# A change to a kernel

A Trainium2 kernel in raw Bass. Each change is traced through the code before it is run; then its result is given, and at the end why.

## The inputs

From the reference program:

~~~python
kernel_name = 'mk_gnn_preln_d1_gnn_r8_884bc8'
~~~

The reference program's inputs, by name, type and shape:

~~~text
x: float32 [12500, 128]
src: int32 [400000]
dst: int32 [400000]
edge_attr_32: float32 [400000, 32]
edge_weight1: float32 [400000, 1]
node_vec1: float32 [12500, 1]
L0_gnn_w_src: float32 [128, 128]
L0_gnn_b_src: float32 [128]
L0_gnn_w_dst: float32 [128, 128]
L0_gnn_fc_w1: float32 [32, 64]
L0_gnn_fc_b1: float32 [64]
L0_gnn_fc_w2: float32 [64, 64]
L0_gnn_fc_b2: float32 [64]
L0_gnn_fc_w3: float32 [64, 128]
L0_gnn_fc_b3: float32 [128]
L0_gnn_w_sep: float32 [128, 256]
L0_gnn_b_sep: float32 [256]
L0_gnn_alpha_dot: float32 [1, 8, 16]
L0_gnn_w_proj: float32 [128, 128]
L0_gnn_b_proj: float32 [128]
~~~

## The kernel

This version passes the check below. Parts that the changes do not touch are left out, as marked.

~~~python
import concourse.bass as bass
from concourse import mybir
from contextlib import ExitStack
P = 128
N, E, C = 12500, 400000, 128
RAD, FC = 32, 64
H, AH = 8, 16
NB = -(-N // P)
CE = 2 * P
TE = 2 * CE
SUB = TE // P
NT = -(-E // CE)
G = 16
LAG = 28
NI = -(-(NT + NB - 1) // (2 * G)) * 2 * G
# ... lines 16 to 19 left out
NK = NI // P
# ... lines 21 to 24 left out
AW = H * HV
EC = E // P
BIG = 1e30
PARTS = 2
# ... lines 29 to 32 left out
def need(eng, sem, count):
    if isinstance(count, int) and count <= 0:
        return
    eng.wait_ge(sem, count)
def drive(eng, body, total, unroll):
    last = total // unroll - 1
# ... lines 39 to 45 left out
def stream(eng, step, last=NG + 2):
# ... lines 47 to 49 left out
def gnn_kernel(nc, x, src, dst, edge_attr, edge_weight, w_src, b_src, w_dst, fc_w1, fc_b1, fc_w2, fc_b2,
# ... lines 51 to 55 left out
    def sb(name, shape, dt=f32):
        return ctx.enter_context(nc.sbuf_tensor(name, shape, dt))
    def dram(name, shape, dt=f32):
        return nc.dram_tensor(name, shape, dt, kind="Internal").ap()
# ... lines 60 to 71 left out
    attrs_by_low = dram("attrs_by_low", (E, RAD))
    attrs = dram("attrs", (NQ * TE, RAD))
    attr_t_sorted = dram("attr_t_sorted", (NQ * 2, 2 * RAD, P))
    idx_rows = dram("idx_rows", (2 * NG, P, 2 * G), i32)
    rel_rows = dram("rel_rows", (NI, CE), bf16)
    ea_rows = dram("ea_rows", (NI, CE))
# ... lines 78 to 81 left out
    sums = dram("sums", (NI, P, AW))
    with ctx:
        ident = sb("ident", [P, P])
        iota_row = sb("iota_row", [P, P])
        first_node = sb("first_node", [P, 1])
        row_number = sb("row_number", [P, 1])
        keep = sb("keep", [P, NI])
        rel_tab = sb("rel_tab", [P, 2 * NI])
# ... lines 90 to 96 stand in the diff
        wv = sb("wv", [P, C])
        wproj = sb("wproj", [P, C])
        adot = sb("adot", [P, 4, 32])
        b1 = sb("b1", [P, 1])
        b2 = sb("b2", [P, 1])
        b3 = sb("b3", [P, 1])
        ba = sb("ba", [P, 1])
        bval = sb("bval", [P, H, 2, AH])
        bproj = sb("bproj", [P, C])
        score_bias = sb("score_bias", [P, 1])
        sel = sb("sel", [P, G])
        head_of = sb("head_of", [P, H])
        head_of_t = sb("head_of_t", [H, P])
        z_ps = ctx.enter_context(nc.psum_tensor("z_ps", [P, 512], f32))
        xT_ps = ctx.enter_context(nc.psum_tensor("xT_ps", [P, 512], f32))
        a_ps = ctx.enter_context(nc.psum_tensor("a_ps", [P, 512], f32))
        v_ps = ctx.enter_context(nc.psum_tensor("v_ps", [P, 512], f32))
        sc_ps = ctx.enter_context(nc.psum_tensor("sc_ps", [P, 512], f32))
        misc_ps = ctx.enter_context(nc.psum_tensor("misc_ps", [P, 512], f32))
        rad_ps = ctx.enter_context(nc.psum_tensor("rad_ps", [P, 2, 512], f32))
        PS = [v[:, :] for v in (z_ps, xT_ps, a_ps, v_ps, sc_ps, misc_ps)] + [rad_ps[:, 0], rad_ps[:, 1]]
# ... lines 118 to 124 left out
        with ExitStack() as part, nc.Block() as block:
            def tb(name, shape, dt=f32):
                return part.enter_context(nc.sbuf_tensor(name, shape, dt))
            def ts(name):
                return part.enter_context(nc.semaphore(name))
# ... lines 130 to 156 left out
            def _(pool):
                pool.memset(ident[:, :], 0.0).then_inc(s_const, 1)
# ... lines 159 to 198 left out
        with ExitStack() as part, nc.Block() as block:
            def tb(name, shape, dt=f32):
                return part.enter_context(nc.sbuf_tensor(name, shape, dt))
            def ts(name):
                return part.enter_context(nc.semaphore(name))
# ... lines 204 to 236 left out
            def _(sp):
                flag = sp.value_load(unsorted[0:1, 0:1], min_val=0, max_val=1)
                with sp.If(flag == 1):
                    for n, moving, n_digit, n_ops, free, loaded, vec, prod, (scat, go) in loops:
                        with sp.Fori(0, NS) as t:
# ... lines 242 to 248 left out
                            if moving:
                                rows = subtiles(edge_attr if n == 0 else attrs_by_low)
# ... lines 251 to 263 left out
            def _(pool):
                flag = pool.value_load(unsorted[0:1, 0:1], min_val=0, max_val=1)
                with pool.If(flag == 1):
# ... lines 267 to 270 left out
                    for n, moving, n_digit, n_ops, free, loaded, vec, prod, (scat, go) in loops:
                        if not moving:
                            continue
                        with pool.Fori(0, NS) as t:
                            for s in range(SS):
                                pool.wait_ge(vec, (t * SS + s + 1) * n_ops)
                                pool.sem_inc(go, 1)
                                at = bass.IndirectOffsetOnAxis(ap=where[:, s:s + 1], axis=0)
# ... lines 279 to 293 left out
            def _(dve):
                flag = dve.value_load(unsorted[0:1, 0:1], min_val=0, max_val=1)
                with dve.If(flag == 1):
# ... lines 297 to 302 left out
                    for n, moving, n_digit, n_ops, free, loaded, vec, prod, (scat, go) in loops:
# ... lines 304 to 312 left out
                        with dve.Fori(0, NS) as t:
                            dve.wait_ge(loaded, (t + 1) * 16 * ((3 if n == 0 else 1) + int(moving)))
                            for s in range(SS):
                                def done(ins, k):
# ... lines 317 to 357 left out
        with ExitStack() as part, nc.Block() as block:
            def tb(name, shape, dt=f32):
                return part.enter_context(nc.sbuf_tensor(name, shape, dt))
            def ts(name):
                return part.enter_context(nc.semaphore(name))
            S = 7
# ... lines 364 to 395 left out
            ea_g = tb("ea_g", [P, 2, CE])
# ... lines 397 to 421 left out
            s_out = [ts(f"rows_stored{u}") for u in range(2)]
# ... lines 423 to 429 left out
            def prepass_at(b, d):
                return (b - d) // S if b >= d and (b - d) % S == 0 and (b - d) // S < NK else None
            n_loads = 4 + 8 + 1 + 2 * H + 4
            @block.sync
            def _(sp):
                sp.dma_start(firsts[:, :], dst_s[1:NT, 0:1].rearrange("t a -> a t"),
                             allow_slow_non_contiguous=True).then_inc(s_f, 16)
                sp.wait_ge(s_wz, 1)
                loads = []
# ... lines 439 to 445 stand in the diff
                for hd in range(H):
                    loads.append((adot_in[AH * hd:AH * (hd + 1), hd:hd + 1], alpha_dot[0, hd, :].rearrange("(k a) -> k a", a=1)))
                    loads.append((ba[AH * hd:AH * (hd + 1), :], column(b_sep[2 * AH * hd:2 * AH * hd + AH])))
                loads += [(wsep[:, :, :, :].rearrange("p h t k -> p (h t k)"), w_sep), (wproj[:, :], w_proj),
                          (bval[:, :, :, :].rearrange("p h t k -> p (h t k)"), spread(b_sep, P)),
                          (bproj[:, :], spread(b_proj, P))]
                for to, frm in loads:
                    sp.dma_start(to, frm).then_inc(s_wl, 16)
                def store_nodes(b):
                    sp.wait_ge(s_src, b + 1)
# ... lines 456 to 466 stand in the diff
                    sp.dma_start(rel_rows[rows, :], rel_b[:, u]).then_inc(s_out[u], 16)
                    sp.wait_ge(s_idxd, 2 * k + 1)
                    sp.dma_start(idx_rows[8 * k:8 * (k + 1)].rearrange("g p c -> p g c"),
                                 idx_t[:, u].rearrange("p (g c) -> p g c", g=8)).then_inc(s_out[u], 16)
# ... lines 471 to 477 left out
                sp.dma_start(pen_rows[NI:NI + 1, :], pen[0:1, 0]).then_inc(s_out[0], 16)
                sp.wait_ge(s_line, 16)
                sp.wait_ge(s_word, 3)
                sp.dma_start(lines[:, :, 0:NI], per_item.unsqueeze(0)).then_inc(s_line, 16)
# ... lines 482 to 489 stand in the diff
            def _(pool):
                pool.iota(iota_w[:, :], [[1, NI]], base=0, channel_multiplier=0,
                          allow_small_or_imprecise_dtypes=True).then_inc(s_io, 1)
                pool.iota(item_number[:, :], [[P, NK]], base=0, channel_multiplier=1,
                          allow_small_or_imprecise_dtypes=True).then_inc(s_io, 1)
                def gather_rows(k):
                    u = k % 2
# ... lines 497 to 503 stand in the diff
                    pool.indirect_dma_start(drow[:, u, 0:1], None, flat(dst_s).rearrange("(e a) -> e a", a=1),
                                            bass.IndirectOffsetOnAxis(ap=prev_c[:, k:k + 1], axis=0)).then_inc(s_dg[u], 16)
                    pool.indirect_dma_start(src_g[:, u], None, src_s, at).then_inc(s_sg[u], 16)
                    pool.indirect_dma_start(ea_g[:, u], None, ea_s, at).then_inc(s_eg[u], 16)
                for k in range(NK):
                    gather_rows(k)
            @block.vector
            def _(dve):
                for t in (w1, w2, adot):
                    dve.memset(t[(slice(None),) * len(t.shape)], 0.0)
# ... lines 514 to 524 left out
                for n, (a, z) in enumerate(pieces):
                    last = dve.tensor_scalar(below[:, a:z], PS[4 + n][:, 0:z - a], first_node[:, :], None, ALU.is_lt)
                last.then_inc(s_v, 1)
# ... lines 528 to 530 left out
                dve.scalar_tensor_tensor(begun_by[:, :], first_node[:, :], 1.0 / P, begun_by[:, :], ALU.mult, ALU.add).then_inc(s_v, 1)
# ... lines 532 to 535 left out
                dve.tensor_reduce(head_of[:, :], ident[:, :].rearrange("p (a h) -> p h a", h=H), mybir.AxisListType.X, ALU.add).then_inc(s_sel, 1)
# ... lines 537 to 540 left out
                dve.tensor_copy(columns[:, :, :].rearrange("p a k -> p (a k)"), PS[3][:, 0:2 * NK]).then_inc(s_ci, 1)
                dve.wait_ge(s_ci, 1)
                dve.wait_ge(s_io, 2)
                dve.scalar_tensor_tensor(chunk_f[:, :], columns[:, 0], -1.0, item_number[:, :], ALU.mult, ALU.add).then_inc(s_ci, 1)
# ... lines 545 to 550 left out
                dve.tensor_scalar(prev_f[:, :], chunk_f[:, :], float(CE), -1.0, ALU.mult, ALU.add).then_inc(s_ci, 1)
# ... lines 552 to 563 left out
                dve.tensor_scalar(rstd[:, :], rstd[:, :], 1.0 / C, 1e-5, ALU.mult, ALU.add).then_inc(s_bn, 1)
# ... lines 565 to 569 left out
                dve.scalar_tensor_tensor(shift[:, :], mean[:, :], -0.5, rstd[:, :], ALU.mult, ALU.mult).then_inc(s_rstd, 1)
# ... lines 571 to 581 left out
                def steering(n):
                    if n == 0:
                        dve.wait_ge(s_word, 3)
                        dve.tensor_scalar(moves[:, :, 1:G], keep[0:1, :].rearrange("o (w i) -> o w i", i=G)[:, :, 1:G], -1.0, 1.0, ALU.mult, ALU.add).then_inc(s_word, 1)
                    elif n == 1:
                        dve.wait_ge(s_word, 4)
                        dve.tensor_tensor(moves[:, :, :], moves[:, :, :], weights[:, :, :], ALU.mult).then_inc(s_word, 1)
# ... lines 589 to 594 left out
                    elif n == 4:
                        dve.wait_ge(s_wl, 16 * n_loads)
                        dve.tensor_copy(wa[:, :].rearrange("p (h k) -> p h k", h=H), wsep[:, :, 0, :])
                        dve.tensor_copy(wv[:, :].rearrange("p (h k) -> p h k", h=H), wsep[:, :, 1, :])
                        for q in range(4):
                            last = dve.tensor_scalar(adot[:, q, H * q:H * (q + 1)], adot_in[:, :], 0.8, None, ALU.mult)
                        last.then_inc(s_sel, 1)
# ... lines 602 to 606 left out
                    dve.wait_ge(s_p0, b + 1)
                    dve.tensor_tensor(dst_parts[:, b % S, 1], PS[4 + b % 2][:, 0:C], dst_parts[:, b % S, 0], ALU.subtract).then_inc(s_p1, 1)
                def item_steps(k):
# ... lines 610 to 616 stand in the diff
                    dve.wait_ge(s_dg[u], 32 * (k // 2 + 1))
                    dve.tensor_scalar(rel[:, u], d, base_c[:, k:k + 1], -1.0, ALU.add, ALU.max).then_inc(s_row, 1)
                    dve.tensor_tensor(chg[:, u], d, drow[:, u, 0:CE], ALU.not_equal).then_inc(s_row, 1)
# ... lines 620 to 628 left out
                    dve.tensor_scalar(pen[:, u], chg[:, u], -BIG, None, ALU.mult)
                    dve.tensor_reduce(item_rows[:, 1, k:k + 1], chg[:, u, 1:CE], mybir.AxisListType.X, ALU.add).then_inc(s_row, 1)
                    dve.tensor_scalar(item_rows[:, 0, k:k + 1], chg[:, u, 0:1], -BIG, None, ALU.mult)
# ... lines 632 to 634 left out
                    dve.tensor_scalar(item_rows[:, 1, k:k + 1], item_rows[:, 1, k:k + 1], -BIG, None, ALU.mult).then_inc(s_row, 1)
                    dve.wait_ge(s_row, b + 8)
                    dve.tensor_scalar(mask[:, u], inside[:, u], -BIG, None, ALU.mult).then_inc(s_row, 1)
# ... lines 638 to 644 stand in the diff
                                    turned_ps[u][:, CE:2 * CE].rearrange("p (r i) -> p i r", r=2)).then_inc(s_idxd, 1)
                dve.wait_ge(s_w, 48)
                for b in range(NB):
# ... lines 648 to 658 left out
                dve.tensor_scalar(score_bias[:, :], PS[6][:, 0:1], 0.25, None, ALU.mult)
# ... lines 660 to 674 left out
            def _(act):
# ... lines 676 to 694 left out
                for b in range(NB):
# ... lines 696 to 700 left out
                    if b == 92:
                        act.wait_ge(s_table, 4)
                        act.activation(item_lines[:, :], PS[7][0:3 * NK, 0:P], ACT.Copy).then_inc(s_itc, 1)
            @block.tensor
            def _(pe):
                pe.wait_ge(s_v, 1)
                pe.wait_ge(s_f, 16)
                for n, (a, z) in enumerate(pieces):
                    last = pe.matmul(PS[4 + n][:, 0:z - a], lhsT=ones[0:1, :], rhs=firsts[:, a:z], start=True, stop=True)
                last.then_inc(s_table, 1)
                pe.wait_ge(s_v, 5)
                for n in range(2):
                    for k in range(NK):
                        last = pe.matmul(PS[3][:, NK * n + k:NK * n + k + 1], lhsT=begun[0:NB, P * k + 1 - n:P * (k + 1) + 1 - n], rhs=ones[0:NB, 0:1],
# ... lines 715 to 733 left out
                def turn(k):
# ... lines 735 to 739 left out
                    for r in range(2):
                        last = pe.transpose(turned_ps[u][:, CE + r * P:CE + (r + 1) * P], rel[:, u, r * P:(r + 1) * P], ident[:, :])
# ... lines 742 to 756 left out
                pe.wait_ge(s_idxd, 2 * NK)
                for s in range(4):
                    for q in range(4):
                        pe.matmul(PS[6][32 * s:32 * s + 32, 0:1], lhsT=adot[:, q], rhs=ba[:, :], start=(q == 0), stop=(q == 3),
                                  tile_position=(0, 32 * s))
                pe.transpose(PS[6][0:H, P:2 * P], head_of[:, :], ident[:, :]).then_inc(s_table, 1)
        node_stage.close()
        with ExitStack() as part, nc.Block() as block:
            def tb(name, shape, dt=f32):
                return part.enter_context(nc.sbuf_tensor(name, shape, dt))
            def ts(name):
                return part.enter_context(nc.semaphore(name))
            U, R, V = 4, 4, 32
            KS = 21
            AHEAD = U - 1
            attr = tb("attr", [P, U, P])
            win = tb("win", [P, U, 2, PARTS, C], f32r)
            rel_bc = tb("rel_bc", [P, U, TE], bf16)
            ea_bc = tb("ea_bc", [P, U, TE])
            idx = tb("idx", [P, 2, 2 * G], i32)
            gath = tb("gath", [P, U, SUB, C])
            hotT = tb("hotT", [P, 2, TE], f32r)
            h1 = tb("h1", [P, 2, CE])
            h2 = tb("h2", [P, 2, CE])
            rads = tb("rads", [P, 2, TE])
            msgT = tb("msgT", [P, 2, TE])
            sil = tb("sil", [P, 8, TE])
# ... lines 784 to 805 left out
            s_attr = [ts(f"attr_in{u}") for u in range(U)]
            s_win = [ts(f"window_in{u}") for u in range(U)]
            s_ea = [ts(f"edge_weight_in{u}") for u in range(U)]
            s_gath = [ts(f"gathered{u}") for u in range(U)]
# ... lines 810 to 812 left out
            s_z1, s_h1, s_z2, s_h2, s_rad, s_rads = ts("z1_done"), ts("h1_done"), ts("z2_done"), ts("h2_done"), ts("rad_done"), ts("rad_scaled")
# ... lines 814 to 819 left out
            def there(t):
                return not isinstance(t, int) or 0 <= t < NTILE
            def group(n):
# ... lines 823 to 828 stand in the diff
                                 ap=[[G * TE, NG], [TE, 4], [4 * TE, 4], [1, TE + 1]])
            mask_by_row = mask_rows.rearrange("(n q a i) e -> n a q (i e)", q=4, a=4, i=2)
            @block.sync
            def _(sp):
                at = {}
                def steer_to(g, j):
                    half = j % (G // 2)
                    if half == 0 or j == AHEAD:
                        at["word"] = sp.value_load(steer[0:1, bass.ds(2 * g + j // (G // 2), 1)], min_val=0, max_val=NB * STEP - 1)
                        at["block"] = at["word"] // STEP
                        for m in range(1, 2 * half):
                            at["block"] = at["block"] + (at["word"] // 2 ** (m - 1)) % 2
                    out = []
                    for i in range(2):
                        m = 2 * half + i
                        if m:
                            at["block"] = at["block"] + (at["word"] // 2 ** (m - 1)) % 2
                        at["block"] = nc.s_assert_within(sp.snap(at["block"]), 0, NB - 1, skip_runtime_bounds_check_because="there are NB blocks")
                        chunk = nc.s_assert_within(2 * (G * g + j) + i - at["block"], 0, TPAD - 1,
                                                   skip_runtime_bounds_check_because="the numbers of an item's chunk and block add up to its own")
                        out.append((chunk, at["block"]))
                    return out
                def load(g, j, attr_v):
                    t = G * g + j
                    u = j % U
                    items = steer_to(g, j)
                    need(sp, s_z1, t - U + 1)
                    for i, (c, b) in enumerate(items):
                        sp.dma_start(attr[2 * RAD * i:2 * RAD * (i + 1), u], attr_v[bass.ds(c, 1)].rearrange("o f e -> (o f) e")).then_inc(s_attr[u], 16)
                    need(sp, s_D, t - U + 1)
                    for i, (c, b) in enumerate(items):
                        sp.dma_start(win[:, u, i].rearrange("p n c -> p (n c)").bitcast(f32), msg_dst[bass.ds(b, 1)].rearrange("o p c -> p (o c)")).then_inc(s_win[u], 16)
                    need(sp, s_rads, t - U + 1)
                    need(sp, s_hotT, t - U + 1)
                    sp.dma_start(rel_bc[:, u], edges(rel_rows)[bass.ds(t, 1), :].broadcast_to((P, TE))).then_inc(s_win[u], 16)
                    sp.dma_start(ea_bc[:, u], edges(ea_rows)[bass.ds(t, 1), :].broadcast_to((P, TE))).then_inc(s_ea[u], 16)
                def load_masks(n):
                    need(sp, s_soft, KS * n - 1)
                    for a in range(4):
                        rows = slice(32 * a, 32 * (a + 1))
                        sp.dma_start(mask[rows, :],
                                     mask_by_row[bass.ds(n, 1), a].rearrange("o q e -> (o q) e").unsqueeze(1).broadcast_to((4, H, TE))).then_inc(s_pm, 16)
                        sp.dma_start(pen[rows, 0:TE + 1],
# ... lines 872 to 880 left out
                def stepper(attr_v):
                    def step(g, j):
                        t = G * g + j
                        if there(t + AHEAD):
                            load(*later(g, j, AHEAD), attr_v)
                        if there(t) and j == 1:
                            if not (isinstance(g, int) and g == 0):
                                sp.wait_ge(s_gath[U - 1], 64 * U * g)
                                sp.dma_start(idx[:, 1], idx_rows[bass.ds(2 * g + 1, 1)].rearrange("o p c -> p (o c)")).then_inc(s_idx[1], 16)
                        if there(t) and j == 9 and group(g + 1):
                            sp.wait_ge(s_gath[U - 1], 64 * U * g + 128)
# ... lines 892 to 896 left out
                    for half in range(2):
                        sp.dma_start(idx[:, half], idx_rows[half]).then_inc(s_idx[half], 16)
# ... lines 899 to 909 left out
            def _(pool):
                def gather(g, j):
# ... lines 912 to 917 left out
                    for s in range(SUB):
                        at = SUB * (j % 8) + s
                        pool.indirect_dma_start(gath[:, u, s], None, msg_src,
                                                bass.IndirectOffsetOnAxis(ap=idx[:, j // 8, at:at + 1], axis=0)).then_inc(s_gath[u], 16)
                stream(pool, gather, NG)
            @block.vector
            def _(dve):
                def soft(n, j):
                    k = KS * n
                    if j == 1:
# ... lines 928 to 930 left out
                        dve.scalar_tensor_tensor(shifted[:, :], sc_ps[:, :], score_bias[:, :], mask[:, :], ALU.add, ALU.add).then_inc(s_soft, 1)
# ... lines 932 to 934 left out
                    elif j == 3:
                        dve.tensor_tensor_scan(bwd[:, :][:, ::-1], pen[:, 1:TE + 1][:, ::-1], shifted[:, :][:, ::-1], -BIG, ALU.add, ALU.max).then_inc(s_soft, 1)
                        dve.wait_ge(s_soft, k + 2)
                        dve.tensor_scalar(ends[:, 0:G], sel[:, :], fwd[:, TE - 1:TE], None, ALU.mult).then_inc(s_soft, 1)
                    elif j == 4:
                        dve.wait_ge(s_soft, k + 4)
                        dve.tensor_scalar(ends[:, G:2 * G], sel[:, :], bwd[:, 0:1], None, ALU.mult).then_inc(s_soft, 1)
# ... lines 942 to 952 left out
                    elif j == 6:
# ... lines 954 to 956 left out
                        dve.tensor_tensor(carried[:, :, :], misc_ps[:, 0:2 * G].rearrange("p (w n) -> p w n", n=G),
                                          sel[:, :].unsqueeze(1).broadcast_to((P, 2, G)), ALU.mult).then_inc(s_soft, 1)
# ... lines 959 to 971 left out
                    elif j == 10:
# ... lines 973 to 976 left out
                        dve.tensor_scalar(drop_w[:, :], ident[0:H, 0:H], drop[:, :], None, ALU.mult).then_inc(s_soft, 1)
# ... lines 978 to 980 left out
                def prepare_hotT(g, j):
                    t = G * g + j
                    dve.wait_ge(s_win[j % U], 48 * (4 * g + j // U) + 48)
                    need(dve, s_D, t - 1)
                    dve.tensor_scalar(hotT[:, j % 2], rel_bc[:, j % U], row_number[:, :], None, ALU.is_equal).then_inc(s_hotT, 1)
                def scale_rad(g, j):
# ... lines 987 to 994 stand in the diff
                    need(dve, s_agg, a - 1)
                    dve.tensor_tensor(hot[:, u], iota_row[:, :].unsqueeze(1).broadcast_to((P, SUB, P)),
# ... lines 997 to 1000 left out
                    at = 32 * (j % 4) + H * (j // 4)
                    dve.tensor_tensor(wval[:, u, :, :, 0:AH],
                                      vals[:, bass.ds(G * (g % 2) + j, 1)].rearrange("p o s (h k) -> p (o s) h k", h=H),
                                      wT[:, :, at:at + H].unsqueeze(3).broadcast_to((P, SUB, H, AH)), ALU.mult).then_inc(s_wv, 1)
                def accumulate(g, j):
# ... lines 1006 to 1010 left out
                    if j == 0:
                        dve.wait_ge(s_soft, KS * g + KS)
                        dve.tensor_tensor(rescaled[:, :].rearrange("p (h k) -> p h k", h=H), before.rearrange("p (h k) -> p h k", h=H),
                                          factor[:, :].unsqueeze(2).broadcast_to((P, H, HV)), ALU.mult).then_inc(s_clear, 1)
# ... lines 1015 to 1017 left out
                    dve.scalar_tensor_tensor(run[:, r, 0], before, keep[:, bass.ds(2 * a, 1)], rad_ps[:, 0, CE:CE + AW],
                                             ALU.mult, ALU.add).then_inc(s_run, 1)
                    dve.wait_ge(s_run, 2 * a + 1)
                    dve.scalar_tensor_tensor(run[:, r, 1], run[:, r, 0], keep[:, bass.ds(2 * a + 1, 1)], rad_ps[:, 1, CE:CE + AW],
                                             ALU.mult, ALU.add).then_inc(s_run, 1)
                def step(g, j):
                    t = G * g + j
                    q = j % 2
                    if there(t):
                        dve.wait_ge(s_xT, t + 1)
                        dve.wait_ge(s_rads, t + 1)
                        need(dve, s_v, t - 1)
                        dve.tensor_tensor(msgT[:, q], xT_ps[:, :], rads[:, q], ALU.mult).then_inc(s_msg, 1)
                    if there(t - LAG + 1):
                        weigh(*later(g, j, 1 - LAG))
                    if there(t - LAG):
                        accumulate(*later(g, j, -LAG))
                    if there(t) and there(t + 2):
                        prepare_hotT(*later(g, j, 2))
                    if group(g - 1):
                        soft(g - 1, j)
                    if there(t):
                        dve.wait_ge(s_a, t + 1)
                        dve.wait_ge(s_sil, t + 1)
                        dve.scalar_tensor_tensor(sil[:, j % 8], a_ps[:, :], 0.25, sil[:, j % 8], ALU.mult, ALU.add).then_inc(s_al, 1)
                        if there(t + 1):
                            scale_rad(*later(g, j, 1))
# ... lines 1045 to 1049 left out
                scale_rad(0, 0)
                stream(dve, step)
            @block.scalar
            def _(act):
                def first(g, j):
                    t = G * g + j
                    act.wait_ge(s_z1, t + 1)
                    need(act, s_z2, t - 1)
                    act.activation(h1[:, j % 2], z_ps[:, 0:CE], ACT.Silu, bias=b1[:, :]).then_inc(s_h1, 1)
                def second(g, j):
                    t = G * g + j
                    act.wait_ge(s_z2, t + 1)
                    need(act, s_rad, t - 1)
                    act.activation(h2[:, j % 2], z_ps[:, 0:CE], ACT.Silu, bias=b2[:, :]).then_inc(s_h2, 1)
                def copy_values(g, j):
# ... lines 1065 to 1067 left out
                    act.activation(vals[:, bass.ds(G * (g % 2) + j, 1)].rearrange("p o s c -> p (o s c)"), v_ps[:, :], ACT.Copy).then_inc(s_vout, 1)
                def copy_weights(g, j):
                    a = G * g + j
                    need(act, s_agg, a - 1)
                    at = 32 * (j % 4) + H * (j // 4)
                    act.activation(wval[:, j % 2, :, :, AH], wT[:, :, at:at + H], ACT.Copy).then_inc(s_pc, 1)
                def step(g, j):
# ... lines 1075 to 1082 left out
                    if there(t - LAG + 1):
                        copy_weights(*later(g, j, 1 - LAG))
                    if there(t) and there(t + 1):
                        first(*later(g, j, 1))
                    if there(t - 1):
                        copy_values(*later(g, j, -1))
                    if there(t):
                        act.wait_ge(s_a, t + 1)
                        need(act, s_sc, 4 * g + j // 4 - 1)
                        act.activation(sil[:, j % 8], a_ps[:, :], ACT.Silu, bias=ba[:, :]).then_inc(s_sil, 1)
                        if there(t + 1):
                            second(*later(g, j, 1))
# ... lines 1095 to 1098 left out
                        act.activation(drop[:, :], drop[:, :], ACT.Exp).then_inc(s_exp, 1)
                first(0, 0)
                second(0, 0)
# ... lines 1102 to 1129 stand in the diff
                    pe.wait_ge(s_hotT, t + 1)
                    need(pe, s_msg, t)
# ... lines 1132 to 1138 stand in the diff
                    a = G * g + j
                    pe.wait_ge(s_hot, a + 1)
                    pe.wait_ge(s_wv, a + 1)
                    pe.wait_ge(s_pc, a + 1)
                    need(pe, s_run, 2 * a)
                    for i in range(2):
                        for r in range(2):
                            s = 2 * i + r
                            last = pe.matmul(rad_ps[:, i, CE:CE + AW], lhsT=hot[:, j % 2, s], rhs=wval[:, j % 2, s].rearrange("p h k -> p (h k)"),
                                             start=(r == 0), stop=(r == 1))
                    last.then_inc(s_agg, 1)
                def scores(g, w):
                    pe.wait_ge(s_al, G * g + 4 * w + 4)
                    if w == 0:
                        need(pe, s_soft, KS * (g - 1) + 1)
# ... lines 1154 to 1160 stand in the diff
                    if j == 5:
                        pe.wait_ge(s_soft, KS * n + 5)
                        need(pe, s_soft, KS * (n - 1) + KS)
# ... lines 1164 to 1168 left out
                    elif j == 10:
                        pe.wait_ge(s_exp, n + 1)
                        pe.wait_ge(s_soft, KS * n + 12)
                        for s in range(SUB):
                            last = pe.transpose(misc_ps[:, s * P:(s + 1) * P], shifted[:, s * P:(s + 1) * P], ident[:, :])
                        last.then_inc(s_wp, 1)
# ... lines 1175 to 1178 left out
                def step(g, j):
                    t = G * g + j
                    q = j % 2
# ... lines 1182 to 1192 stand in the diff
                        aggregate(*later(g, j, -LAG))
                    if j % 4 == 0 and there(t - 1):
                        scores(g if j else g - 1, j // 4 - 1 if j else 3)
                    if group(g - 1):
                        soft(g - 1, j)
                    if there(t):
                        pe.wait_ge(s_msg, t + 1)
                        need(pe, s_al, t)
                        pe.matmul(a_ps[:, :], lhsT=wa[:, :], rhs=msgT[:, q], start=True, stop=True).then_inc(s_a, 1)
                        if there(t + 1):
# ... lines 1203 to 1214 stand in the diff
                stream(pe, step)
        with ExitStack() as part, nc.Block() as block:
            def tb(name, shape, dt=f32):
                return part.enter_context(nc.sbuf_tensor(name, shape, dt))
            def ts(name):
                return part.enter_context(nc.semaphore(name))
            S, NP, CH = 7, NB // 2, 14
# ... lines 1222 to 1230 left out
            s_xb, s_bias, s_bw, s_out = ts("rows_biased"), ts("biases_added"), ts("bias_projected"), ts("out_stored")
# ... lines 1232 to 1239 left out
            def load_sums(eng, q, i):
                u = q % S
                last = eng.value_load(last_item[0:1, 2 * q + i:2 * q + i + 1], min_val=0, max_val=NI - 1)
                need(eng, s_mean, 4 * (q - S + 1))
                eng.dma_start(agg[:, u, i].rearrange("p h k -> p (h k)"), sums[bass.ds(last, 1)].rearrange("o p c -> p (o c)")).then_inc(s_in[u], 16)
            @block.sync
            def _(sp):
                load_x(sp, 0)
                def store(c):
                    sp.wait_ge(s_fin, CH // 2 * (c + 1))
                    if c < NB // CH - 1:
                        sp.dma_start(out[P * CH * c:P * CH * (c + 1), :].rearrange("(b p) c -> p b c", p=P), rows_x[:, CH * c:CH * (c + 1)]).then_inc(s_out, 16)
                    else:
                        sp.dma_start(out[P * CH * c:P * (NB - 1), :].rearrange("(b p) c -> p b c", p=P), rows_x[:, CH * c:NB - 1]).then_inc(s_out, 16)
                        sp.dma_start(out[P * (NB - 1):N, :], rows_x[0:tail, NB - 1]).then_inc(s_out, 16)
# ... lines 1255 to 1259 left out
                sp.wait_ge(s_out, 16 * (NB // CH + 1))
            @block.gpsimd
            def _(pool):
                pool.wait_ge(s_bw, 4)
                for q in range(NP):
                    pair = rows_x[:, 2 * q:2 * q + 2]
                    pool.wait_ge(s_mean, 4 * q + 4)
                    pool.tensor_tensor(shared[:, q % 2], bias_out[:, :].unsqueeze(1).broadcast_to((P, 2, C)),
                                       share[:, q % S].unsqueeze(2).broadcast_to((P, 2, C)), ALU.mult).then_inc(s_bias, 1)
# ... lines 1269 to 1319 left out
            def _(pe):
# ... lines 1321 to 1324 left out
                def turn(q):
                    pe.wait_ge(s_mean, 4 * q + 3)
                    need(pe, s_Ts, q if q > 1 else 0)
                    for i in range(2):
                        last = pe.transpose(PS[q % 2][:, i * P:(i + 1) * P], mean[:, q % S, i], ident[:, :])
                    last.then_inc(s_T, 1)
                def project(q):
                    pe.wait_ge(s_Ts, q + 2)
                    need(pe, s_fin, q - 1)
                    for i in range(2):
                        last = pe.matmul(PS[2 + q % 2][:, i * C:(i + 1) * C], lhsT=meanT[:, q % S, i], rhs=wproj[:, :], start=True, stop=True)
# ... lines 1336 to 1344 left out
def kernel(**inputs):
# ... lines 1346 to 1351 left out
    for name in _INS:
# ... lines 1353 to 1356 left out
        args.append(nc.dram_tensor(f"in_{name}", a.shape, _mybir.dt.from_np(a.dtype), kind="ExternalInput").ap())
# ... lines 1358 to 1361 left out
    args.append(nc.dram_tensor("in_edge_attr_t", a.shape, _mybir.dt.from_np(a.dtype), kind="ExternalInput").ap())
# ... lines 1363 to 1366 left out
~~~

## The check

Each version is built for the chip and then run in the instruction-level simulator with its race detector on. The run must end, and the outputs must be finite and agree with the reference within bounds. A version can fail by a data race, a semaphore race, a deadlock, NaN or inf, wrong values, a read of memory that it has not written, or a refusal by the build. The simulator fills memory that was never written with NaN and refuses most reads of bytes that still belong to an earlier tile.

## Change 1, to the kernel above

~~~diff
--- before.py
+++ after.py
@@ -90,7 +90,7 @@
         steer = sb("steer", [1, NI // G], i32)
         last_item = sb("last_item", [1, P], i32)
         unsorted = sb("unsorted", [1, 1], i32)
-        w1 = sb("w1", [P, 2, P])
+        w1 = sb("w1", [P, P])
         w2 = sb("w2", [P, P])
         w3 = sb("w3", [P, C])
         wa = sb("wa", [P, C])
@@ -439,7 +439,7 @@
                 for i in range(2):
                     cols = slice(FC * i, FC * (i + 1))
                     for r in range(2):
-                        loads.append((w1[RAD * (2 * i + r):RAD * (2 * i + r + 1), r, cols], fc_w1))
+                        loads.append((w1[RAD * (2 * i + r):RAD * (2 * i + r + 1), FC * r:FC * (r + 1)], fc_w1))
                     loads += [(w2[cols, cols], fc_w2), (w3[cols, :], fc_w3),
                               (b1[cols, :], column(fc_b1)), (b2[cols, :], column(fc_b2))]
                 loads.append((b3[:, :], column(fc_b3)))
@@ -456,11 +456,13 @@
                     sp.dma_start(msg_src[P * b:P * (b + 1), :], src_out[:, b % S]).then_inc(s_nst[b % S], 16)
                     sp.wait_ge(s_p1, b + 1)
                     sp.dma_start(msg_dst[b], dst_parts[:, b % S].rearrange("p n c -> p (n c)").bitcast(f32)).then_inc(s_nst[b % S], 16)
+                ea_by_half = ea_rows.rearrange("(t i) e -> t (i e)", i=2).rearrange("t (r i e) -> t i r e", r=2, i=2)
                 def store_rows(k):
                     u = k % 2
                     rows = slice(P * k, P * (k + 1))
                     sp.wait_ge(s_eg[u], 16 * (k // 2 + 1))
-                    sp.dma_start(ea_rows[rows, :], ea_g[:, u]).then_inc(s_out[u], 16)
+                    for r in range(2):
+                        sp.dma_start(ea_by_half[P // 2 * k:P // 2 * (k + 1), :, r], ea_g[:, u, P * r:P * (r + 1)]).then_inc(s_out[u], 16)
                     sp.wait_ge(s_row, RS * (k + 1))
                     sp.dma_start(pen_rows[rows, :], pen[:, u]).then_inc(s_out[u], 16)
                     sp.dma_start(mask_rows[rows, :], mask[:, u]).then_inc(s_out[u], 16)
@@ -482,8 +484,8 @@
                 sp.wait_ge(s_pens, 4)
                 sp.dma_start(row_pens.rearrange("(o g) n -> o (g n)", o=1), pens[:, :, :, :].rearrange("o g w n -> o (g w n)")).then_inc(s_line, 16)
                 sp.wait_ge(s_line, 48)
-                sp.wait_ge(s_out[0], 80 * ((NK + 1) // 2) + 16)
-                sp.wait_ge(s_out[1], 80 * (NK // 2))
+                sp.wait_ge(s_out[0], 96 * ((NK + 1) // 2) + 16)
+                sp.wait_ge(s_out[1], 96 * (NK // 2))
                 for j in range(S):
                     sp.wait_ge(s_nst[j], 32 * (NB // S))
             @block.gpsimd
@@ -497,7 +499,7 @@
                     if k == 0:
                         pool.wait_ge(s_ci, CI)
                     need(pool, s_row, RS * (k - 1))
-                    need(pool, s_out[u], 80 * (k // 2))
+                    need(pool, s_out[u], 96 * (k // 2))
                     pool.sem_inc(s_go, 1)
                     at = bass.IndirectOffsetOnAxis(ap=chunk_c[:, k:k + 1], axis=0)
                     pool.indirect_dma_start(drow[:, u, 1:CE + 1], None, dst_s, at).then_inc(s_dg[u], 16)
@@ -610,7 +612,7 @@
                     u = k % 2
                     b = RS * k
                     d = drow[:, u, 1:CE + 1]
-                    need(dve, s_out[u], 80 * (k // 2))
+                    need(dve, s_out[u], 96 * (k // 2))
                     need(dve, s_turn, k - 1)
                     dve.wait_ge(s_sg[u], 16 * (k // 2 + 1))
                     dve.tensor_copy(src_f[:, u], src_g[:, u]).then_inc(s_row, 1)
@@ -638,7 +640,7 @@
                 def indices(k):
                     u = k % 2
                     dve.wait_ge(s_turn, k + 1)
-                    need(dve, s_out[u], 80 * (k // 2))
+                    need(dve, s_out[u], 96 * (k // 2))
                     dve.tensor_copy(idx_t[:, u].rearrange("p (i r) -> p i r", r=2),
                                     turned_ps[u][:, 0:CE].rearrange("p (r i) -> p i r", r=2)).then_inc(s_idxd, 1)
                     dve.tensor_copy(rel_tab[:, CE * k:CE * (k + 1)].rearrange("p (i r) -> p i r", r=2),
@@ -823,6 +825,11 @@
                 return not isinstance(n, int) or 0 <= n < NG
             def later(g, j, d):
                 return g + (j + d) // G, (j + d) % G
+            def half_major(s):
+                at = P * (2 * (s % 2) + s // 2)
+                return slice(at, at + P)
+            def of_item(v, i):
+                return v.rearrange("p (r i e) -> p i r e", r=2, i=2)[:, i]
             def edges(v):
                 return v.rearrange("(t i) e -> t (i e)", i=2)
             pen_by_row = bass.AP(tensor=pen_rows.tensor, offset=pen_rows.offset,
@@ -987,8 +994,8 @@
                     t = G * g + j
                     dve.wait_ge(s_rad, t + 1)
                     dve.wait_ge(s_ea[j % U], 16 * (4 * g + j // U) + 16)
-                    dve.scalar_tensor_tensor(rads[:, j % 2].rearrange("p (i e) -> p i e", i=2), rad_ps[:, :, 0:CE], b3[:, :],
-                                             ea_bc[:, j % U].rearrange("p (i e) -> p i e", i=2), ALU.add, ALU.mult).then_inc(s_rads, 1)
+                    dve.scalar_tensor_tensor(rads[:, j % 2].rearrange("p (r e) -> p r e", r=2), rad_ps[:, :, 0:CE], b3[:, :],
+                                             ea_bc[:, j % U].rearrange("p (r e) -> p r e", r=2), ALU.add, ALU.mult).then_inc(s_rads, 1)
                 def weigh(g, j):
                     a = G * g + j
                     u = j % 2
@@ -1102,28 +1109,36 @@
                 stream(act, step)
             @block.tensor
             def _(pe):
-                def z1(g, j):
+                def z1(g, j, i):
                     t = G * g + j
-                    pe.wait_ge(s_attr[j % U], 32 * (4 * g + j // U) + 32)
-                    need(pe, s_h2, t)
-                    for r in range(2):
-                        last = pe.matmul(z_ps[:, r * P:(r + 1) * P], lhsT=w1[:, r], rhs=attr[:, j % U], start=True, stop=True)
-                    last.then_inc(s_z1, 1)
+                    rows = slice(FC * i, FC * (i + 1))
+                    if i == 0:
+                        pe.wait_ge(s_attr[j % U], 32 * (4 * g + j // U) + 32)
+                        need(pe, s_h2, t)
+                    done = pe.matmul(z_ps[:, i * P:(i + 1) * P], lhsT=w1[rows, :], rhs=attr[rows, j % U], start=True, stop=True,
+                                     tile_position=(FC * i, 0))
+                    if i == 1:
+                        done.then_inc(s_z1, 1)
                 def z2(g, j):
                     t = G * g + j
                     pe.wait_ge(s_h1, t + 1)
                     pe.matmul(z_ps[:, 0:CE], lhsT=w2[:, :], rhs=h1[:, j % 2], start=True, stop=True).then_inc(s_z2, 1)
                 def radial(g, j):
                     t = G * g + j
+                    ahead = there(t + 1)
                     pe.wait_ge(s_h2, t + 1)
+                    if ahead:
+                        z1(*later(g, j, 1), 0)
                     need(pe, s_rads, t)
                     need(pe, s_run, 2 * (t - LAG))
-                    for r in range(2):
-                        for i in range(2):
-                            rows, edges_r = slice(FC * i, FC * (i + 1)), slice(r * P, (r + 1) * P)
-                            last = pe.matmul(rad_ps[:, i, edges_r], lhsT=w3[rows, :], rhs=h2[rows, j % 2, edges_r], start=True, stop=True,
-                                             tile_position=(FC * i, 0))
+                    for i in range(2):
+                        for r in (1, 0):
+                            rows = slice(FC * r, FC * (r + 1))
+                            last = pe.matmul(rad_ps[:, r, i * P:(i + 1) * P], lhsT=w3[rows, :], rhs=h2[rows, j % 2, i * P:(i + 1) * P],
+                                             start=True, stop=True, tile_position=(FC * r, 0))
                     last.then_inc(s_rad, 1)
+                    if ahead:
+                        z1(*later(g, j, 1), 1)
                 def dst_part(g, j):
                     t = G * g + j
                     pe.wait_ge(s_win[j % U], 48 * (4 * g + j // U) + 48)
@@ -1132,7 +1147,7 @@
                     for i in range(2):
                         cols = slice(CE * i, CE * (i + 1))
                         for n in range(PARTS):
-                            last = pe.matmul(xT_ps[:, cols], lhsT=win[:, j % U, i, n], rhs=hotT[:, j % 2, cols],
+                            last = pe.matmul(of_item(xT_ps[:, :], i), lhsT=win[:, j % U, i, n], rhs=hotT[:, j % 2, cols].rearrange("p (r e) -> p r e", r=2),
                                              start=(i == 0 and n == 0), stop=False, skip_group_check=True)
                     last.then_inc(s_D, 1)
                 def aggregate(g, j):
@@ -1154,7 +1169,7 @@
                     for half in range(2):
                         cols = slice(CE * half, CE * (half + 1))
                         for a in range(4):
-                            last = pe.matmul(sc_ps[32 * a:32 * a + 32, cols], lhsT=adot[:, w], rhs=sil[:, (4 * w + a) % 8, cols],
+                            last = pe.matmul(sc_ps[32 * a:32 * a + 32, cols].rearrange("p (r e) -> p r e", r=2), lhsT=adot[:, w], rhs=of_item(sil[:, (4 * w + a) % 8], half),
                                              start=(w == 0 and half == 0), stop=(w == 3), tile_position=(0, 32 * a), skip_group_check=True)
                     last.then_inc(s_sc, 1)
                 def soft(n, j):
@@ -1182,11 +1197,9 @@
                     if there(t):
                         pe.wait_ge(s_gath[j % U], 64 * (4 * g + j // U) + 64)
                         for s in range(SUB):
-                            last = pe.matmul(xT_ps[:, s * P:(s + 1) * P], lhsT=gath[:, j % U, s], rhs=ident[:, :], is_transpose=True,
+                            last = pe.matmul(xT_ps[:, half_major(s)], lhsT=gath[:, j % U, s], rhs=ident[:, :], is_transpose=True,
                                              start=False, stop=True, skip_group_check=True)
                         last.then_inc(s_xT, 1)
-                        if there(t + 1):
-                            z1(*later(g, j, 1))
                     if there(t - LAG):
                         if there(t):
                             pe.wait_ge(s_rads, t + 1)
@@ -1203,12 +1216,13 @@
                             z2(*later(g, j, 1))
                         need(pe, s_vout, t)
                         for s in range(SUB):
-                            last = pe.matmul(v_ps[:, s * P:(s + 1) * P], lhsT=msgT[:, q, s * P:(s + 1) * P], rhs=wv[:, :], start=True, stop=True)
+                            last = pe.matmul(v_ps[:, s * P:(s + 1) * P], lhsT=msgT[:, q, half_major(s)], rhs=wv[:, :], start=True, stop=True)
                         last.then_inc(s_v, 1)
                         if there(t + 1):
                             radial(*later(g, j, 1))
                             dst_part(*later(g, j, 1))
-                z1(0, 0)
+                z1(0, 0, 0)
+                z1(0, 0, 1)
                 z2(0, 0)
                 radial(0, 0)
                 dst_part(0, 0)
~~~

### Trace

1. The hunks, in order.
- `w1` shrinks from [P, 2, P] to [P, P], and its four loads target columns `FC*r`.
- `ea_rows` is stored by two DMAs per `k` through `ea_by_half`, and the `s_out` factors go from 80 to 96 at the final waits, in `gather_rows`, `item_steps` and `indices`.
- `half_major` and `of_item` are new helpers.
- `scale_rad` renames its axis to r.
- `z1` takes an item `i`, uses row tiles, and moves into `radial`.
- `radial` swaps the roles of i and r.
- `dst_part`, `scores`, the gather transposes and the `v_ps` matmuls get permuted columns.
- The prologue calls `z1` twice.

2. `w1`: who writes it? The memset loop uses `(slice(None),) * len(t.shape)`, so a 2-D tile is zeroed whole. The loads put `fc_w1` (32 by 64) at rows 0:32 cols 0:64, rows 32:64 cols 64:128, rows 64:96 cols 0:64 and rows 96:128 cols 64:128. Rows `32*(2i+r)` are still used, so all four pieces are placed and the rest is zero. The load count is 4 + 8 + 1 + 2H + 4 as before, equal to `n_loads`.

3. `z1` values. `attr` row 64i+32r+f holds feature f of item i, half r. For item i, `lhsT=w1[rows, :]` is [64, 128] and `rhs=attr[rows, j % U]` is [64, 128]. The output at partition 64r+c, column 128i+e, is the sum over f of fc_w1[f, c] times that attribute. The partition half is now r and the column block is i. `b1`, `w2` and `b2` are the same for both halves, so h1 and h2 keep this layout correctly.

4. `radial`: `w3[rows]` with rows 64r and `h2[rows, j % 2, i*P:(i+1)*P]` go to `rad_ps[:, r, i*P:(i+1)*P]`. Bank r is always fed by row tile 64r, so two row tiles never share a `rad_ps` bank here. All four blocks are written with start True, and columns CE and up, which `aggregate` uses, are untouched.

5. `scale_rad` therefore yields `rads` in order (r, i, e). Is `ea_bc` in that order? `ea_by_half` views tile t's 512 words as (r, i, e) and indexes it [t, i, r, e]. For k=0, r=1 the destination is [64, 2, 128], item row p = 2t+i, and the source is `ea_g[:, u, 128:256]`, half 1. Offsets are 512t + 256r + 128i + e. The two DMAs cover every word, and `edges(ea_rows)` reads the row back as r, i, e. That matches.

6. Are shapes [64, 2, 128] and [128, 128] acceptable to the DMA? The Trainium skill's DMA page warns about an SBUF pattern whose later dim steps partitions. Here the SBUF operand keeps its partitions in dim 0 and only the DRAM side is split, just as `mask[rows, :]` [32, TE] meets a (4, H, TE) DRAM pattern. Each run is 512 bytes. The closing fact is that form, already built.

7. Counts on `s_out[u]`: each k now has two ea stores plus pen, mask, rel and idx, six times 16, or 96. At k=2 the waits need 96; the final ones need 96 times the trips, plus 16 for the extra pen row. The four printed wait sites all changed. Whether an omitted line also waits on `s_out` cannot be seen.

8. Permutation downstream. `half_major` gives blocks 0, 2, 1, 3 for s=0, 1, 2, 3; with s = 2i+r this is 2r+i, matching `rads`. `dst_part` maps hotT columns (i, r, e) to `of_item(xT_ps, i)`, runs at 128i and 256+128i. The first matmul has start True and clears the bank's bits; item 1's first write lands on clear bits and overwrites, then n=1 and the transposes add. So xT_ps and msgT are (r, i, e), and so are a_ps and sil. `scores` reads `of_item(sil, half)` and writes sc_ps at `CE*half` as (r, e), so softmax order is unchanged. `v_ps` block s reads `msgT` at `half_major(s)`, so `vals` keeps its order. All outputs stay in one bank, with 256 moving columns in `dst_part` and `scores`.

9. Does moving `z1` deadlock? `radial(t)` at PE step t-1 first awaits `s_h2` t+1, then z1(t+1, 0) awaits the attr slot and `s_h2` t+1, already met. Attr of t+1 is loaded at SP step t-2 and needs `s_z1`, `s_D`, `s_rads` and `s_hotT` no more than t-2, all earlier. At t=0 it needs slot 1, an initial load; those load lines are omitted, but AHEAD is 3. In the middle, at j=15, `later` gives (g+1, 0). At t = NTILE-1 `ahead` is false and z1 of that tile came from `radial(NTILE-2)`. `first(t+1)` on ScalarE waits for `s_z1` t+2, now met earlier than before.

10. Hazards on z_ps and attr: z1(t+1) overwrites z_ps only after `s_h2` t+1, so z_ps has been read for h2 of t. The increment sits on i=1; the Trainium skill's TensorE page says matmuls complete in program order, so it covers i=0 and releases the attr slot safely. `first` reads z_ps only after both halves.

11. Row tiles: do i=0 (tile 0) and i=1 (tile 64) write the z_ps bank together? The PSUM page says two row tiles into one bank and quadrant collide. In the steady state four radial matmuls stand between them, including two of tile 0, which must follow z1(.,0) in that tile. In the prologue `z1(0, 0, 0)` and `z1(0, 0, 1)` are adjacent, into columns 0:128 and 128:256 of one bank, with no wait between. On the chip this pair could overlap. Whether the simulator's detector examines two writes of one in-order engine is not stated in the code; their bytes are disjoint and PE issue is in order.

12. Weighing: the values, counts and waits close. The riskiest new access is the adjacent prologue pair in z_ps, separated in steady state by the interleaved radial matmuls and closed in the prologue only by program order and disjoint columns. A pass is the likelier forecast, with a PSUM bank conflict as the main alternative.

Verdict before the run: it passes the check (chance of passing: 69 in 100).

### Result

The version failed with a data race.

~~~text
PsumBankConflict: PSUM bank conflict (core 0): PE WRITE(z_ps) and the earlier PE WRITE(z_ps) both use PSUM bank 0, partitions 0-31, and nothing orders them: the earlier instruction is PE instruction #401 and engine PE is only synchronized with PE instructions through #400. PSUM collision: two Tensor Engine matmuls from different row tiles (stationary operands at SBUF partitions 0 and 64, tiling mode 64x128) write the same PSUM bank quadrant (partitions 0-127 and 0-127) without ordering. The PE array runs different row tiles of one tiling mode concurrently; on trn2 this is NRT error 1004 (PSUM_COLLISION) at 4 or more fp32 columns per matmul and silently wrong sums at 1-2 columns.
Prior Instruction I-136071 :  PE Matmult wait:S[attr_in0]>=32 out=[dt.float32@z_ps_set:[[512, 128], [1, 128]]] in=[dt.float32@attr_set:[[512, 64], [1, 128]], dt.float32@w1_set:[[128, 64], [1, 128]]] start_tensor_calc=True stop_tensor_calc=True tile_size=(64, 128) tile_position=(0, 0) 
Current Instruction I-136072 :  PE Matmult out=[dt.float32@z_ps_set+128:[[512, 128], [1, 128]]] in=[dt.float32@attr_set+32768:[[512, 64], [1, 128]], dt.float32@w1_set+8192:[[128, 64], [1, 128]]] start_tensor_calc=True stop_tensor_calc=True tile_size=(64, 128) tile_position=(64, 0)  update:S[z1_done]++1
~~~

## Trying a fix

Step 11 found it: PE instruction #401 is `z1(0, 0, 0)`, the earlier write, at tile_position (0, 0); the reported one is `z1(0, 0, 1)` at (64, 0). Both write `z_ps`, bank 0. The repair makes item 1 wait for item 0's completion, at every call.

~~~diff
--- before.py
+++ after.py
@@ -814,4 +814,5 @@
             s_pm, s_go, s_clear = ts("masks_in"), ts("gathers_begun"), ts("cleared")
             s_z1, s_h1, s_z2, s_h2, s_rad, s_rads = ts("z1_done"), ts("h1_done"), ts("z2_done"), ts("h2_done"), ts("rad_done"), ts("rad_scaled")
+            s_z1_item0 = ts("z1_item0_done")
             s_hotT, s_D, s_xT, s_msg = ts("hotT_done"), ts("dst_rows_done"), ts("xT_done"), ts("message_done")
             s_a, s_sil, s_al, s_v, s_vout = ts("alpha_in_done"), ts("silu_done"), ts("alpha_done"), ts("values_done"), ts("values_copied")
@@ -1116,8 +1117,9 @@
                         pe.wait_ge(s_attr[j % U], 32 * (4 * g + j // U) + 32)
                         need(pe, s_h2, t)
+                    else:
+                        pe.wait_ge(s_z1_item0, t + 1)
                     done = pe.matmul(z_ps[:, i * P:(i + 1) * P], lhsT=w1[rows, :], rhs=attr[rows, j % U], start=True, stop=True,
                                      tile_position=(FC * i, 0))
-                    if i == 1:
-                        done.then_inc(s_z1, 1)
+                    done.then_inc(s_z1 if i == 1 else s_z1_item0, 1)
                 def z2(g, j):
                     t = G * g + j
~~~

Item 0 of tile t raises the new semaphore to t + 1, and item 1 waits for exactly that, so the two row tiles are ordered in the prologue and in the loop alike. The matmul waited for is always issued earlier on the same engine, so no cycle arises. The risks are one more semaphore and a fault elsewhere that the early stop hid, such as the permuted patterns of `dst_part` or `scores`; both look smaller than even. Chance of passing: 83 in 100.

The patched version passed the check.

The run confirms that a completion wait between the two halves clears the report; the patched version was not run on a chip. It cures the fault and keeps the row tiles, giving up any overlap of the two `z_ps` writes. In the loop, where four radial matmuls stand between them, the wait may be more order than needed: no run tested it alone. A wait in the prologue only, untried, would leave the two writes in the loop with no wait between them that covers the first.

## Why change 1 failed

The PSUM page of the Trainium skill decides the case: matmuls from different row tiles may not write one bank × quadrant at the same time, and software must order them. Disjoint columns do not help. Before the change, `z1` used full-height `w1[:, r]` with no `tile_position`, so no second row tile wrote the bank. The page reports error 1004 measured at 4 or more columns; with 128 per matmul, an overlap on a chip would be expected to raise it.

The trace in hindsight. Step 11 named the very pair and the PSUM rule, and then let it go: "Whether the simulator's detector examines two writes of one in-order engine is not stated". Step 12 closed it with "program order and disjoint columns". Neither closes it, and the result shows that the check reports such a pair.

Step 11 also took the four radial matmuls between the halves in steady state as enough. The printed code had no semaphore wait on `z1(.,0)` there. The patched version waits on those trips too, so no run shows whether they would have been reported.

Step 10 holds as far as it goes: completion in program order supports one increment on the last matmul. It does not keep the two writes apart in time.

To carry over. When a matmul is split into row tiles (different `tile_position` rows), check that any two of them that write one PSUM bank × quadrant are ordered, for example by a wait that covers the completion of the earlier one. Issue order and disjoint columns alone do not order them, and neither does a wait that does not cover the completion of the earlier one.
